# Deep-layer attention: how the additive window mask is placed in the two score banks, and the mask table behind it

A Trainium2 kernel in raw Bass, reviewed for correctness before it was run.

## The reference

~~~python
import numpy as np
import jax
import jax.numpy as jnp
def _softmax(x, axis=-1):
    return jax.nn.softmax(x, axis=axis)
def _gelu(x):
    return jax.nn.gelu(x, approximate=True)
def _silu(x):
    return jax.nn.silu(x)
def _sigmoid(x):
    return jax.nn.sigmoid(x)
def _layernorm(x, axis=-1, eps=1e-05):
    m = jnp.mean(x, axis=axis, keepdims=True)
    v = jnp.var(x, axis=axis, keepdims=True)
    return (x - m) / jnp.sqrt(v + eps)
def _scatter_add(tgt, idx, src, axis=0):
    return tgt.at[idx].add(src)
def _segment_sum(src, seg, n):
    return jax.ops.segment_sum(src, seg, n)
kernel_name = 'mk_seq_preln_d1_jaxref_r8_d6c5cf'
def setup_inputs(seed: int=0):
    np.random.seed(seed)
    _w = jnp.asarray
    def _L0_attn_setup():
        import jax, jax.numpy as jnp
        import numpy as np
        DIM = 128
        NUM_HEADS = 16
        HEAD_DIM = DIM // NUM_HEADS
        SCALE = HEAD_DIM ** (-0.5)
        WINDOW = 32
        EXT = WINDOW // 2
        B, N = (4, 512)
        def _local_attention(x, w_qkv, b_qkv, w_proj, b_proj):
            b, n, c = x.shape
            h, hd, w, e = (NUM_HEADS, HEAD_DIM, WINDOW, EXT)
            g = n // w
            kw_len = w + 2 * e
            qkv = (x @ w_qkv.T + b_qkv).reshape(b, n, 3, h, hd).transpose(2, 0, 3, 1, 4)
            q, k, v = (qkv[0], qkv[1], qkv[2])
            qw = q.reshape(b, h, g, w, hd)
            kp = jnp.pad(k, ((0, 0), (0, 0), (e, e), (0, 0)))
            vp = jnp.pad(v, ((0, 0), (0, 0), (e, e), (0, 0)))
            idx = jnp.arange(g)[:, None] * w + jnp.arange(kw_len)[None, :]
            kw = kp[:, :, idx]
            vw = vp[:, :, idx]
            dots = jnp.einsum('bhgqd,bhgkd->bhgqk', qw, kw) * SCALE
            pos = idx - e
            valid = (pos >= 0) & (pos < n)
            dots = jnp.where(valid[None, None, :, None, :], dots, -jnp.inf)
            attn = jax.nn.softmax(dots, axis=-1)
            out = jnp.einsum('bhgqk,bhgkd->bhgqd', attn, vw)
            out = out.reshape(b, h, n, hd).transpose(0, 2, 1, 3).reshape(b, n, c)
            return out @ w_proj.T + b_proj
        key = jax.random.key(seed)
        ks = jax.random.split(key, 5)
        x = jax.random.normal(ks[0], (B, N, DIM), dtype=jnp.float32)
        w_qkv = jax.random.normal(ks[1], (3 * DIM, DIM), dtype=jnp.float32) * 0.02
        b_qkv = jnp.zeros((3 * DIM,), dtype=jnp.float32)
        w_proj = jax.random.normal(ks[2], (DIM, DIM), dtype=jnp.float32) * 0.02
        b_proj = jnp.zeros((DIM,), dtype=jnp.float32)
        return {'x': x, 'w_qkv': w_qkv, 'b_qkv': b_qkv, 'w_proj': w_proj, 'b_proj': b_proj}
    _L0_attn_in = _L0_attn_setup()
    def _L0_ffn_setup():
        import jax, jax.numpy as jnp
        import numpy as np
        DIM = 128
        DEPTH = 6
        HEADS = 16
        DIM_HEAD = 64
        WINDOW = 32
        INNER = HEADS * DIM_HEAD
        DIM_INNER = int(DIM * 4 * 2 / 3)
        QK_SCALE = 8.0
        def shift_tokens(t):
            a, s = jnp.split(t, 2, -1)
            s = jnp.pad(s, ((0, 0), (1, 0), (0, 0)))[:, :-1]
            return jnp.concatenate([a, s], -1)
        def l2norm(t):
            return t / jnp.maximum(jnp.linalg.norm(t, axis=-1, keepdims=True), 1e-12)
        def rotate_half(x):
            x1, x2 = jnp.split(x, 2, -1)
            return jnp.concatenate([-x2, x1], -1)
        def rotary_tables(n):
            half = jnp.arange(0, DIM_HEAD, 2, dtype=jnp.float32)
            inv_freq = 1.0 / 10000.0 ** (half / DIM_HEAD)
            t = jnp.arange(n, dtype=jnp.float32)
            freqs = t[:, None] * inv_freq[None, :]
            freqs = jnp.concatenate([freqs, freqs], -1)
            base_scale = (half + 0.4 * DIM_HEAD) / (1.4 * DIM_HEAD)
            power = (t - n // 2) / (WINDOW // 2)
            scale = base_scale[None, :] ** power[:, None]
            scale = jnp.concatenate([scale, scale], -1)
            return (freqs, scale)
        def local_attention(q, k, v):
            b, h, n, d = q.shape
            w = WINDOW
            nw = n // w
            bq = q.reshape(b, h, nw, w, d)
            bk = k.reshape(b, h, nw, w, d)
            bv = v.reshape(b, h, nw, w, d)
            def look(t):
                p = jnp.pad(t, ((0, 0), (0, 0), (1, 0), (0, 0), (0, 0)))
                return jnp.concatenate([p[:, :, :nw], p[:, :, 1:]], axis=3)
            bk2, bv2 = (look(bk), look(bv))
            seq = jnp.arange(n).reshape(nw, w)
            seq_p = jnp.pad(seq, ((1, 0), (0, 0)), constant_values=-1)
            jt = jnp.concatenate([seq_p[:nw], seq_p[1:]], axis=1)
            it = seq[:, :, None]
            jb = jt[:, None, :]
            mask = (it < jb) | (it > jb + w) | (jb == -1)
            sim = jnp.einsum('bhwie,bhwje->bhwij', bq, bk2) * QK_SCALE
            sim = jnp.where(mask, -jnp.finfo(sim.dtype).max, sim)
            attn = jax.nn.softmax(sim, -1)
            out = jnp.einsum('bhwij,bhwje->bhwie', attn, bv2)
            return out.reshape(b, h, n, d)
        def attn_layer(x, Wqkv, qs, ksc, Wo):
            b, n, _ = x.shape
            qkv = x @ Wqkv
            q, k, v = jnp.split(qkv, 3, -1)
            sh = lambda t: t.reshape(b, n, HEADS, DIM_HEAD).transpose(0, 2, 1, 3)
            q, k, v = (sh(q), sh(k), sh(v))
            q = l2norm(q) * qs
            k = l2norm(k) * ksc
            freqs, scale = rotary_tables(n)
            cos, sin = (jnp.cos(freqs), jnp.sin(freqs))
            q = q * cos * scale + rotate_half(q) * sin * scale
            inv = 1.0 / scale
            k = k * cos * inv + rotate_half(k) * sin * inv
            out = local_attention(q, k, v)
            out = out.transpose(0, 2, 1, 3).reshape(b, n, INNER)
            return out @ Wo
        def ffn_layer(x, g, bln, W1, b1, W2, b2):
            mu = x.mean(-1, keepdims=True)
            var = ((x - mu) ** 2).mean(-1, keepdims=True)
            xn = (x - mu) / jnp.sqrt(var + 1e-05) * g + bln
            hg = xn @ W1 + b1
            a, gate = jnp.split(hg, 2, -1)
            return a * jax.nn.gelu(gate, approximate=False) @ W2 + b2
        key = jax.random.key(seed)
        ks = jax.random.split(key, 8)
        B, N = (2, 256)
        init = lambda k, shape: jax.random.normal(k, shape, jnp.float32) * 0.02
        return {'x': jax.random.normal(ks[0], (B, N, DIM), jnp.float32), 'Wqkv': init(ks[1], (DEPTH, DIM, 3 * INNER)), 'q_scale': jnp.ones((DEPTH, DIM_HEAD), jnp.float32), 'k_scale': jnp.ones((DEPTH, DIM_HEAD), jnp.float32), 'Wo': init(ks[2], (DEPTH, INNER, DIM)), 'ln_g': jnp.ones((DEPTH, DIM), jnp.float32), 'ln_b': jnp.zeros((DEPTH, DIM), jnp.float32), 'W1': init(ks[3], (DEPTH, DIM, 2 * DIM_INNER)), 'b1': jnp.zeros((DEPTH, 2 * DIM_INNER), jnp.float32), 'W2': init(ks[4], (DEPTH, DIM_INNER, DIM)), 'b2': jnp.zeros((DEPTH, DIM), jnp.float32)}
    _L0_ffn_in = _L0_ffn_setup()
    _d = {'L0_attn_x': _L0_attn_in['x'], 'L0_attn_w_qkv': _L0_attn_in['w_qkv'], 'L0_attn_b_qkv': _L0_attn_in['b_qkv'], 'L0_attn_w_proj': _L0_attn_in['w_proj'], 'L0_attn_b_proj': _L0_attn_in['b_proj'], 'L0_ffn_Wqkv': _L0_ffn_in['Wqkv'], 'L0_ffn_q_scale': _L0_ffn_in['q_scale'], 'L0_ffn_k_scale': _L0_ffn_in['k_scale'], 'L0_ffn_Wo': _L0_ffn_in['Wo'], 'L0_ffn_ln_g': _L0_ffn_in['ln_g'], 'L0_ffn_ln_b': _L0_ffn_in['ln_b'], 'L0_ffn_W1': _L0_ffn_in['W1'], 'L0_ffn_b1': _L0_ffn_in['b1'], 'L0_ffn_W2': _L0_ffn_in['W2'], 'L0_ffn_b2': _L0_ffn_in['b2']}
    _x0 = _d['L0_attn_x']
    _d['L0_attn_x'] = jax.random.normal(jax.random.fold_in(jax.random.key(seed), 1), (16, 256, 128), dtype=_x0.dtype)
    del _x0
    return _d
def reference(L0_attn_x, L0_attn_w_qkv, L0_attn_b_qkv, L0_attn_w_proj, L0_attn_b_proj, L0_ffn_Wqkv, L0_ffn_q_scale, L0_ffn_k_scale, L0_ffn_Wo, L0_ffn_ln_g, L0_ffn_ln_b, L0_ffn_W1, L0_ffn_b1, L0_ffn_W2, L0_ffn_b2):
    def _L0_attn_ref(x, w_qkv, b_qkv, w_proj, b_proj):
        import jax, jax.numpy as jnp
        import numpy as np
        DIM = 128
        NUM_HEADS = 16
        HEAD_DIM = DIM // NUM_HEADS
        SCALE = HEAD_DIM ** (-0.5)
        WINDOW = 32
        EXT = WINDOW // 2
        B, N = (4, 512)
        def _local_attention(x, w_qkv, b_qkv, w_proj, b_proj):
            b, n, c = x.shape
            h, hd, w, e = (NUM_HEADS, HEAD_DIM, WINDOW, EXT)
            g = n // w
            kw_len = w + 2 * e
            qkv = (x @ w_qkv.T + b_qkv).reshape(b, n, 3, h, hd).transpose(2, 0, 3, 1, 4)
            q, k, v = (qkv[0], qkv[1], qkv[2])
            qw = q.reshape(b, h, g, w, hd)
            kp = jnp.pad(k, ((0, 0), (0, 0), (e, e), (0, 0)))
            vp = jnp.pad(v, ((0, 0), (0, 0), (e, e), (0, 0)))
            idx = jnp.arange(g)[:, None] * w + jnp.arange(kw_len)[None, :]
            kw = kp[:, :, idx]
            vw = vp[:, :, idx]
            dots = jnp.einsum('bhgqd,bhgkd->bhgqk', qw, kw) * SCALE
            pos = idx - e
            valid = (pos >= 0) & (pos < n)
            dots = jnp.where(valid[None, None, :, None, :], dots, -jnp.inf)
            attn = jax.nn.softmax(dots, axis=-1)
            out = jnp.einsum('bhgqk,bhgkd->bhgqd', attn, vw)
            out = out.reshape(b, h, n, hd).transpose(0, 2, 1, 3).reshape(b, n, c)
            return out @ w_proj.T + b_proj
        return _local_attention(x, w_qkv, b_qkv, w_proj, b_proj)
    def _L0_ffn_ref(x, Wqkv, q_scale, k_scale, Wo, ln_g, ln_b, W1, b1, W2, b2):
        import jax, jax.numpy as jnp
        import numpy as np
        DIM = 128
        DEPTH = 6
        HEADS = 16
        DIM_HEAD = 64
        WINDOW = 32
        INNER = HEADS * DIM_HEAD
        DIM_INNER = int(DIM * 4 * 2 / 3)
        QK_SCALE = 8.0
        def shift_tokens(t):
            a, s = jnp.split(t, 2, -1)
            s = jnp.pad(s, ((0, 0), (1, 0), (0, 0)))[:, :-1]
            return jnp.concatenate([a, s], -1)
        def l2norm(t):
            return t / jnp.maximum(jnp.linalg.norm(t, axis=-1, keepdims=True), 1e-12)
        def rotate_half(x):
            x1, x2 = jnp.split(x, 2, -1)
            return jnp.concatenate([-x2, x1], -1)
        def rotary_tables(n):
            half = jnp.arange(0, DIM_HEAD, 2, dtype=jnp.float32)
            inv_freq = 1.0 / 10000.0 ** (half / DIM_HEAD)
            t = jnp.arange(n, dtype=jnp.float32)
            freqs = t[:, None] * inv_freq[None, :]
            freqs = jnp.concatenate([freqs, freqs], -1)
            base_scale = (half + 0.4 * DIM_HEAD) / (1.4 * DIM_HEAD)
            power = (t - n // 2) / (WINDOW // 2)
            scale = base_scale[None, :] ** power[:, None]
            scale = jnp.concatenate([scale, scale], -1)
            return (freqs, scale)
        def local_attention(q, k, v):
            b, h, n, d = q.shape
            w = WINDOW
            nw = n // w
            bq = q.reshape(b, h, nw, w, d)
            bk = k.reshape(b, h, nw, w, d)
            bv = v.reshape(b, h, nw, w, d)
            def look(t):
                p = jnp.pad(t, ((0, 0), (0, 0), (1, 0), (0, 0), (0, 0)))
                return jnp.concatenate([p[:, :, :nw], p[:, :, 1:]], axis=3)
            bk2, bv2 = (look(bk), look(bv))
            seq = jnp.arange(n).reshape(nw, w)
            seq_p = jnp.pad(seq, ((1, 0), (0, 0)), constant_values=-1)
            jt = jnp.concatenate([seq_p[:nw], seq_p[1:]], axis=1)
            it = seq[:, :, None]
            jb = jt[:, None, :]
            mask = (it < jb) | (it > jb + w) | (jb == -1)
            sim = jnp.einsum('bhwie,bhwje->bhwij', bq, bk2) * QK_SCALE
            sim = jnp.where(mask, -jnp.finfo(sim.dtype).max, sim)
            attn = jax.nn.softmax(sim, -1)
            out = jnp.einsum('bhwij,bhwje->bhwie', attn, bv2)
            return out.reshape(b, h, n, d)
        def attn_layer(x, Wqkv, qs, ksc, Wo):
            b, n, _ = x.shape
            qkv = x @ Wqkv
            q, k, v = jnp.split(qkv, 3, -1)
            sh = lambda t: t.reshape(b, n, HEADS, DIM_HEAD).transpose(0, 2, 1, 3)
            q, k, v = (sh(q), sh(k), sh(v))
            q = l2norm(q) * qs
            k = l2norm(k) * ksc
            freqs, scale = rotary_tables(n)
            cos, sin = (jnp.cos(freqs), jnp.sin(freqs))
            q = q * cos * scale + rotate_half(q) * sin * scale
            inv = 1.0 / scale
            k = k * cos * inv + rotate_half(k) * sin * inv
            out = local_attention(q, k, v)
            out = out.transpose(0, 2, 1, 3).reshape(b, n, INNER)
            return out @ Wo
        def ffn_layer(x, g, bln, W1, b1, W2, b2):
            mu = x.mean(-1, keepdims=True)
            var = ((x - mu) ** 2).mean(-1, keepdims=True)
            xn = (x - mu) / jnp.sqrt(var + 1e-05) * g + bln
            hg = xn @ W1 + b1
            a, gate = jnp.split(hg, 2, -1)
            return a * jax.nn.gelu(gate, approximate=False) @ W2 + b2
        for i in range(DEPTH):
            x = attn_layer(shift_tokens(x), Wqkv[i], q_scale[i], k_scale[i], Wo[i]) + x
            x = ffn_layer(shift_tokens(x), ln_g[i], ln_b[i], W1[i], b1[i], W2[i], b2[i]) + x
        return x
    x = L0_attn_x
    x = x + _L0_attn_ref(_layernorm(x, axis=-1), L0_attn_w_qkv, L0_attn_b_qkv, L0_attn_w_proj, L0_attn_b_proj)
    x = x + _L0_ffn_ref(_layernorm(x, axis=-1), L0_ffn_Wqkv, L0_ffn_q_scale, L0_ffn_k_scale, L0_ffn_Wo, L0_ffn_ln_g, L0_ffn_ln_b, L0_ffn_W1, L0_ffn_b1, L0_ffn_W2, L0_ffn_b2)
    return x
_drawn_inputs = setup_inputs
def setup_inputs(seed=0):
    import zlib
    import numpy as np
    out = dict(_drawn_inputs(seed))
    spreads = {'L0_attn_b_qkv': (0.0, 0.312),
     'L0_attn_b_proj': (0.0, 0.1),
     'L0_ffn_q_scale': (1.0, 0.6),
     'L0_ffn_k_scale': (1.0, 0.6),
     'L0_ffn_ln_g': (1.0, 0.6),
     'L0_ffn_ln_b': (0.0, 0.8),
     'L0_ffn_b1': (0.0, 0.8),
     'L0_ffn_b2': (0.0, 0.1)}
    factors = {'L0_attn_w_qkv': 8.0, 'L0_ffn_W1': 3.643, 'L0_ffn_W2': 3.567}
    for name, (base, spread) in spreads.items():
        noise = np.random.default_rng([zlib.crc32(name.encode()), seed]).standard_normal(out[name].shape)
        drawn = base * np.exp(spread * noise) if base else spread * noise
        out[name] = jnp.asarray(drawn.astype(out[name].dtype))
    for name, factor in factors.items():
        out[name] = (out[name] * factor).astype(out[name].dtype)
    return out
~~~

## The kernel before

This version passed the check below.

Parts that the change does not touch are left out, as marked.

~~~python
from contextlib import ExitStack
import numpy as np
import concourse.bass as bass
from concourse import mybir
ALU = mybir.AluOpType
ACT = mybir.ActivationFunctionType
F32 = mybir.dt.float32
BF16 = mybir.dt.bfloat16
I32 = mybir.dt.int32
AX_X = mybir.AxisListType.X
P = 128
SEQS, N_TOK, DIM = 16, 256, 128
TOKENS = SEQS * N_TOK
DEPTH = 6
HEADS, DIM_HEAD = 16, 64
INNER = HEADS * DIM_HEAD
DIM_INNER = int(DIM * 4 * 2 / 3)
HEAD_DIM0 = DIM // HEADS
SCALE0 = HEAD_DIM0 ** -0.5
QK_SCALE = 8.0
WINDOW = 32
BLOCK_Q = 64
BLOCK_K = BLOCK_Q + WINDOW
BLOCKS = N_TOK // BLOCK_Q
PADDED = N_TOK + WINDOW
QUADS = 8
UNIT = 512
UNITS = TOKENS // UNIT
LN_EPS = 1e-5
RSQRT_MAGIC = 1597463007.0
NEWTON_OPS = 11
PLACED = (48, 32)
PV_EXTRA = 6
FIRST_N = 2
F_CHUNKS = [(c * P, min(P, DIM_INNER - c * P)) for c in range(-(-DIM_INNER // P))]
NF = len(F_CHUNKS)
PAIRS = 4
WORK_BANKS = 3
WORK_RING = (
# ... lines 40 to 44 left out
PE_REACH = (-3, 2)
ACT_REACH = (-3, 2)
DVE_REACH = (-6, 2)
POOL_REACH = (-1, 2)
SP_REACH = (1, 1)
INSTANCES = DEPTH * SEQS
NORM_LAG = 3
STAGE = 512
STAGE_PIECES = 3 * INNER // STAGE
STAGE_FROM, SPLIT_FROM, LATE_AT, OUTER_AT = 0, 2, 11, 4
FIRST_STEPS = [
# ... lines 56 to 58 left out
STEPS = QUADS
EXP_LAG, PT_LAG, PV_LAG = 1, 2, 3
PROJECT_STEP = 3
INPUT_STEP = 4
DRAIN = PROJECT_STEP + 1
# ... lines 64 to 78 left out
def counts(e, n, pers):
    if isinstance(n, int):
        c = {per: n * per for per in pers}
    else:
        c = {per: (e.snap(n * per) if per > 1 else n) for per in pers}
    return c, {per: v - per for per, v in c.items()}, {per: v + per for per, v in c.items()}
def rsqrt_op(e, i, x, y, a, src, floor, scale):
# ... lines 86 to 97 left out
class AttentionSems:
    def __init__(self, ctx, nc, tag):
        def sem(name):
            return ctx.enter_context(nc.semaphore(f"{tag}_{name}"))
# ... lines 102 to 104 left out
        self.work_free = sem("work_free")
        self.scores = sem("scores")
        self.row_max = sem("row_max")
        self.neg_max = sem("neg_max")
# ... lines 109 to 117 left out
def pe_credit(e, g, s):
    e.sem_inc(s.work_full, FIRST_N * g.items)
    e.sem_inc(s.scores, FIRST_N * 8)
    e.sem_inc(s.pt_full, FIRST_N * 8)
    e.sem_inc(s.pv_full, FIRST_N * 8)
# ... lines 123 to 137 left out
def pe_item(e, g, s, b, item, c, nxt):
    kind, u = item
    j = g.index[item]
    bank = b.work[j % 3]
    before = g.order[j - 3]
    if before in g.dve_index:
        e.wait_ge(s.work_free, c[g.dves] + g.dve_index[before] + 1 - (g.dves if j < 3 else 0))
    else:
        e.wait_ge(s.work_read, c[g.acts] + g.act_index[before] + 1 - (g.acts if j < 3 else 0))
    if kind in ("Q", "K"):
        col = 0 if kind == "Q" else DIM
        tok = slice(g.lead, g.lead + N_TOK)
        mm = e.matmul(bank[:, 0:N_TOK], b.w0[:, col:col + P], b.x0[:, nxt, tok], start=True, stop=True)
    else:
        tok = slice(BLOCK_Q * u, BLOCK_Q * u + BLOCK_K)
        mm = e.matmul(bank[0:BLOCK_K, 0:DIM], b.x0[:, nxt, tok], b.w0[:, 2 * DIM:3 * DIM], start=True, stop=True)
    mm.then_inc(s.work_full, 1)
def pe_scores(e, g, s, b, m, c, par):
    t, row, rows, heads = quad_heads(g, m)
    bank = b.scores[m % 2]
    e.wait_ge(s.exps, c[8] + m - 1)
    if m == 0:
        e.wait_ge(s.work_read, c[g.acts] + g.acts)
    mask = b.maskb[:, t, :].unsqueeze(1).broadcast_to([P, 4, BLOCK_K])
    e.matmul(bank[:, 0:4 * BLOCK_K].rearrange("p (h k) -> p h k", h=4), b.identb[:, :], mask,
             start=True, stop=False, skip_group_check=True)
    r = slice(row, row + rows)
    for j, (slot, _) in enumerate(heads):
        for k in range(2):
            blk = 2 * t + k
            qs = slice(P * t + BLOCK_Q * k, P * t + BLOCK_Q * (k + 1))
            ks = slice(BLOCK_Q * blk, BLOCK_Q * blk + BLOCK_K)
            out = bank[64 * k:64 * k + 64, BLOCK_K * j:BLOCK_K * (j + 1)]
            last = e.matmul(out, b.q0[r, par, slot, qs], b.k0[r, par, ks], start=False, stop=j == 3, skip_group_check=True)
    last.then_inc(s.scores, 1)
def pe_transpose_probs(e, g, s, b, m, c):
    e.wait_ge(s.probs, c[8] + m + 1)
# ... lines 175 to 180 left out
def pe_values(e, g, s, b, m, c, par):
# ... lines 182 to 189 left out
    for k in range(2):
        for j in range(4):
            for quad, t, row, rows, heads in pair:
                slot, h = heads[j]
                blk = 2 * t + k
# ... lines 195 to 203 left out
def lagging(m, lag, c, cp, par, prev, cur):
    if m >= lag:
        return (m - lag, c, par) if cur else None
    return (m - lag + QUADS, cp, 1 - par) if prev else None
def pe_slot(e, g, s, b, n, par, prev, cur, nxt):
    c, cp, cn = counts(e, n, (g.items, g.acts, g.dves, 8, 4, 2, g.outs, 1))
    for m in range(STEPS if cur else DRAIN):
        places = FIRST_STEPS[m] if nxt else ([], [], [])
        if nxt and m == 0:
            e.wait_ge(s.x_hi, cn[2] + 2)
# ... lines 214 to 239 left out
def act_item(e, g, s, b, item, c, nxt):
    kind, u = item
    j = g.index[item]
    bank = b.work[j % 3]
    if kind == "V0":
        return
    e.wait_ge(s.work_full, c[g.items] + j + 1)
    if kind == "Q":
        for r in range(4):
            op = e.activation(b.q0[:, nxt, r, :], bank[:, 0:N_TOK], ACT.Identity, bias=b.qbias[:, r:r + 1],
                              scale=b.rowmask[:, r:r + 1])
        op.then_inc(s.work_read, 1)
    else:
        e.activation(b.k0[:, nxt, g.lead:g.lead + N_TOK], bank[:, 0:N_TOK], ACT.Identity, bias=b.qkb[:, 1:2]).then_inc(s.work_read, 1)
def first_values(v, par, blk):
    flat = v[:, par, blk, 0:4 * (DIM + HEAD_DIM0)].rearrange("p (r x) -> p r x", r=4)
    return flat[:, :, 0:128].rearrange("p r (g y) -> p r g y", g=4)[:, :, :, 0:HEAD_DIM0]
def act_exp(e, g, s, b, m, c, par):
    t, row, rows, heads = quad_heads(g, m)
    e.wait_ge(s.neg_max, c[8] + m + 1)
    e.wait_ge(s.pt_full, c[8] + m - 3)
    for j, (_, h) in enumerate(heads):
        op = e.activation(b.probs[:, m % 4, j, :], b.scores[m % 2][:, BLOCK_K * j:BLOCK_K * (j + 1)], ACT.Exp,
                          bias=b.nmax0[:, m % 2, j:j + 1], scale=SCALE0, accum_out=b.den0[:, m % 4, j:j + 1])
    op.then_inc(s.exps, 1)
# ... lines 265 to 273 left out
def out_number(g, quad):
    return quad // g.quads_per_out if (quad + 1) % g.quads_per_out == 0 else None
def act_slot(e, g, s, b, n, seq, par, prev, cur, nxt, with_input):
    c, cp, cn = counts(e, n, (g.items, g.acts, g.dves, 8, 4, 2, g.outs, 1, 2 * NEWTON_OPS))
    for m in range(STEPS if cur else DRAIN):
        places = FIRST_STEPS[m] if nxt else ([], [], [])
        quad = lagging(m, EXP_LAG, c, cp, par, prev, cur)
        if quad:
# ... lines 282 to 303 left out
def dve_item(e, g, s, b, item, c, nxt):
    kind, u = item
    j = g.index[item]
    bank = b.work[j % 3]
# ... lines 308 to 312 left out
def dve_max(e, g, s, b, m, c, par):
    t, row, rows, heads = quad_heads(g, m)
    e.wait_ge(s.scores, c[8] + m + 1)
    e.tensor_reduce(b.rmax[:, m % 2, :], b.scores[m % 2][:, 0:4 * BLOCK_K].rearrange("p (h k) -> p h k", h=4),
                    AX_X, ALU.max).then_inc(s.row_max, 1)
    e.wait_ge(s.row_max, c[8] + m + 1)
# ... lines 319 to 326 left out
def dve_slot(e, g, s, b, n, seq, par, prev, cur, nxt):
    c, cp, cn = counts(e, n, (g.items, g.acts, g.dves, 8, g.outs, 1))
    for m in range(STEPS if cur else DRAIN):
        if cur:
            dve_max(e, g, s, b, m, c, par)
        quad = lagging(m, EXP_LAG, c, cp, par, prev, cur)
        if quad:
            dve_recip(e, g, s, b, quad[0], quad[1])
        for place in FIRST_STEPS[m] if nxt else ():
            for item in place:
                dve_item(e, g, s, b, item, cn, 1 - par)
# ... lines 338 to 344 left out
def pool_normalise(e, g, s, b, m, c):
    e.wait_ge(s.recip, c[8] + m + 1)
    p = b.probs[:, m % 4, :, :]
    e.tensor_tensor(p, p, b.rden0[:, m % 4, :].unsqueeze(2).broadcast_to([P, 4, BLOCK_K]), ALU.mult).then_inc(s.probs, 1)
def pool_slot(e, g, s, b, n, prev, cur):
    c, cp, _ = counts(e, n, (8,))
    for m in range(STEPS if cur else DRAIN):
        quad = lagging(m, EXP_LAG, c, cp, 0, prev, cur)
        if quad:
# ... lines 354 to 373 left out
class DeepSems:
    def __init__(self, ctx, nc):
        def sem(name):
            return ctx.enter_context(nc.semaphore(f"deep_{name}"))
# ... lines 378 to 390 left out
        self.scaled = sem("scaled")
        self.scores = sem("scores")
        self.neg_max = sem("neg_max")
        self.shifted = sem("shifted")
# ... lines 395 to 429 left out
def pe_deep_credit(e, s):
    e.sem_inc(s.pj_full, FIRST_N * 8)
    e.sem_inc(s.t_full, FIRST_N * 8)
    e.sem_inc(s.v_full, FIRST_N * 4)
    e.sem_inc(s.scores, FIRST_N * PAIRS)
    e.sem_inc(s.shifted, FIRST_N * PAIRS)
    e.sem_inc(s.pt_full, FIRST_N * PAIRS)
# ... lines 437 to 476 left out
DEEP_PERS = (1, 2, NF, 4, 8, NEWTON_OPS) + PLACED
# ... lines 478 to 488 left out
def deep_slots(reach, slot):
    low, high = reach
    for k in range(-high, INSTANCES - low):
        slot(spots(k))
def ring_place(kind, i):
    return next(j for j, item in enumerate(WORK_RING) if item[:2] == (kind, i))
def pe_wait_bank(e, s, at, kind, i):
    j, size = ring_place(kind, i), len(WORK_RING)
    for back in range(WORK_BANKS, 4 * size, WORK_BANKS):
        slots = 0 if j >= back else 1 + (back - j - 1) // size
        user, u, ahead = WORK_RING[(j - back) % size]
        if at(ahead, slots).ok:
# ... lines 501 to 513 left out
            elif user == "up":
                e.wait_ge(s.ff_gated, c[NF] + (u + 1))
            else:
                e.wait_ge(s.ff_residual, c[1] + 1)
            return
def work_bank(b, kind, i):
    return b.work[ring_place(kind, i) % WORK_BANKS]
def three_products(e, out, x_parts, w_parts):
    (xh, xl), (wh, wl) = x_parts, w_parts
    e.matmul(out, xh, wh, start=True, stop=False)
    e.matmul(out, xh, wl, start=False, stop=False)
    return e.matmul(out, xl, wh, start=False, stop=True)
def pe_project_in(e, s, b, at, ahead, u):
    k = at(ahead)
    if not k.ok:
        return
    pe_wait_bank(e, s, at, "pj", u)
    t, isq, half = u // 4, (u // 2) % 2, u % 2
    tok = slice(WINDOW + P * t, WINDOW + P * (t + 1))
    col = (0 if isq else INNER) + 512 * half
    w = slice(col, col + 512)
    if u == 0:
        e.wait_ge(s.x_lo, k.c[2] + 2)
        if k.opens:
            e.wait_ge(s.att_ready, k.layer + 1)
    three_products(e, work_bank(b, "pj", u)[:, :], (b.xh[:, k.par, tok], b.xl[:, k.par, tok]),
                   (b.wh[k.layer % 2][:, w], b.wl[k.layer % 2][:, w])).then_inc(s.pj_full, 1)
def pe_values_in(e, s, b, at, ahead, i):
    k = at(ahead)
    if not k.ok:
        return
    pe_wait_bank(e, s, at, "v", i)
    t, half = divmod(i, 2)
    tok = slice(WINDOW + P * t, WINDOW + P * (t + 1))
    col = 2 * INNER + 512 * half
    w = slice(col, col + 512)
    if i == 0:
        e.wait_ge(s.x_lo, k.c[2] + 2)
        if k.opens:
            e.wait_ge(s.att_ready, k.layer + 1)
    three_products(e, work_bank(b, "v", i)[:, :], (b.xh[:, k.par, tok], b.xl[:, k.par, tok]),
                   (b.wh[k.layer % 2][:, w], b.wl[k.layer % 2][:, w])).then_inc(s.v_full, 1)
def pe_transpose(e, s, b, at, ahead, u):
    k = at(ahead)
    if not k.ok:
        return
    pe_wait_bank(e, s, at, "t", u)
    e.wait_ge(s.scaled, k.c[8] + (u + 1))
    for q in range(4):
        mm = e.transpose(work_bank(b, "t", u)[:, P * q:P * (q + 1)], b.rot[:, u, P * q:P * (q + 1)], b.ident[:, :])
    mm.then_inc(s.t_full, 1)
def pe_scores_of(e, s, b, at, ahead, p):
    k = at(ahead)
    if not k.ok:
        return
    t, half = divmod(p, 2)
    e.wait_ge(s.exps, k.c[4] + p)
    if half == 0:
        e.wait_ge(s.t_copied, k.c[8] + (4 * t + 4))
    mask = b.maskb[:, 2 + t, :].unsqueeze(1).broadcast_to([P, 4, BLOCK_K])
    for parity in range(2):
        e.matmul(b.scores[parity][:, 0:4 * BLOCK_K].rearrange("p (h k) -> p h k", h=4), b.identb[:, :], mask,
                 start=True, stop=False, skip_group_check=True)
    for j in range(4):
        for blk_half, parity in ((0, 0), (1, 1), (0, 1), (1, 0)):
            r = slice(64 * parity, 64 * parity + 64)
            blk, slot = 2 * t + blk_half, 4 * half + j
            mm = e.matmul(b.scores[parity][64 * blk_half:64 * blk_half + 64, BLOCK_K * j:BLOCK_K * (j + 1)],
                          b.q[r, slot, BLOCK_Q * blk:BLOCK_Q * (blk + 1)],
                          b.k[r, k.par, slot, BLOCK_Q * blk:BLOCK_Q * blk + BLOCK_K], start=False, stop=False,
                          skip_group_check=True)
    mm.then_inc(s.scores, 1)
def pe_shift(e, s, b, at, ahead, p):
    k = at(ahead)
    if not k.ok:
        return
    e.wait_ge(s.neg_max, k.c[4] + (p + 1))
    for parity in range(2):
        shift = b.nmax[:, p % 2, 4 * parity:4 * parity + 4].unsqueeze(2).broadcast_to([P, 4, BLOCK_K])
        mm = e.matmul(b.scores[parity][:, 0:4 * BLOCK_K].rearrange("p (h k) -> p h k", h=4), b.identb[:, :], shift,
                      start=False, stop=True, skip_group_check=True)
    mm.then_inc(s.shifted, 1)
def pe_transpose_probs_of(e, s, b, at, ahead, p):
    k = at(ahead)
    if not k.ok:
        return
    e.wait_ge(s.probs, k.c[4] + (p + 1))
    e.wait_ge(s.pt_copied, k.c[4] + p)
    for parity in range(2):
        for j in range(4):
            mm = e.transpose(b.pt[parity][0:BLOCK_K, P * j:P * (j + 1)], b.deep_probs[:, p % 2, 4 * parity + j, :], b.ident[:, :])
    mm.then_inc(s.pt_full, 1)
def pe_values_of(e, s, b, at, ahead, p):
    k = at(ahead)
    if not k.ok:
        return
    t, half = divmod(p, 2)
    e.wait_ge(s.pt_copied, k.c[4] + (p + 1))
    e.wait_ge(s.out_copied, k.c[4] + p)
    if half == 0:
        e.wait_ge(s.v_placed[t], k.c[PLACED[t]] + PLACED[t])
    for j in range(4):
        for blk_half in range(2):
            for parity in range(2):
                h, r = 8 * half + 2 * j + parity, slice(64 * parity, 64 * parity + 64)
                col = P * j + BLOCK_Q * blk_half
                mm = e.matmul(b.out[r, col:col + BLOCK_Q], b.v[:, k.par, 2 * t + blk_half, DIM_HEAD * h:DIM_HEAD * (h + 1)],
                              b.deep_ptf[:, p % 2, 512 * parity + col:512 * parity + col + BLOCK_Q], start=True, stop=True)
    mm.then_inc(s.pv_full, 1)
def pe_project_out(e, s, b, at, ahead):
    k = at(ahead)
    if not k.ok:
# ... lines 626 to 651 left out
def act_copy_t(e, s, b, at, ahead, u):
# ... lines 653 to 657 left out
    if isq and half == 0:
        e.wait_ge(s.scores, k.c[4] + (2 * t + 2 - PAIRS))
    if u == 0:
        e.wait_ge(s.scores, k.c[4] - PAIRS)
    src = work_bank(b, "t", u)[:, :].rearrange("p (h t) -> p h t", h=4)
    slots = slice(4 * half, 4 * half + 4)
    if isq:
        dst = b.q[:, slots, P * t:P * (t + 1)]
    else:
        dst = b.k[:, k.par, slots, WINDOW + P * t:WINDOW + P * (t + 1)]
    e.activation(dst, src, ACT.Copy).then_inc(s.t_copied, 1)
# ... lines 669 to 710 left out
def dve_rope(e, s, b, at, ahead, u):
# ... lines 712 to 714 left out
    t, isq = u // 4, (u // 2) % 2
    first = 0 if isq else 2
    table = b.table[k.layer % 2]
    pj = work_bank(b, "pj", u)[:, :].rearrange("p (h s d) -> p h s d", h=8, s=2)
    cos = table[:, t, first, :].rearrange("p (s d) -> p s d", s=2).unsqueeze(1).broadcast_to([P, 8, 2, 32])
    sin = table[:, t, first + 1, :].rearrange("p (s d) -> p s d", s=2).unsqueeze(1).broadcast_to([P, 8, 2, 32])
    e.wait_ge(s.sq_summed, k.c[8] + (u + 1))
    e.wait_ge(s.rotated, k.c[8] + (u - 1))
# ... lines 723 to 742 left out
def dve_max_of(e, s, b, at, ahead, p):
    k = at(ahead)
    if not k.ok:
        return
    e.wait_ge(s.scores, k.c[4] + (p + 1))
    e.wait_ge(s.shifted, k.c[4] + (p - 1))
    e.tensor_reduce(b.nmax[:, p % 2, :].rearrange("p (b h) -> p b h", b=2),
# ... lines 750 to 766 left out
def pool_input_of(e, s, b, at, ahead):
    k = at(ahead)
    if not k.ok:
        return
    for i, (r, d) in enumerate([(slice(0, 64), 0), (slice(64, P), 1)]):
        e.wait_ge(s.x_hi, k.c[2] + (i + 1))
        if i == 1:
# ... lines 774 to 784 left out
def pool_scale(e, s, b, at, ahead, u):
# ... lines 786 to 791 left out
    col = 2 * HEADS * t + HEADS * isq + 8 * half
    r = b.rs[:, col:col + 8].unsqueeze(2).broadcast_to([P, 8, DIM_HEAD])
    v = b.rot[:, u, :].rearrange("p (h d) -> p h d", h=8)
    e.tensor_tensor(v, v, r, ALU.mult).then_inc(s.scaled, 1)
def pool_normalise_of(e, s, b, at, ahead, p):
# ... lines 797 to 800 left out
    probs = b.deep_probs[:, p % 2, :, :]
    e.tensor_tensor(probs, probs, b.rden[:, p % 2, :].unsqueeze(2).broadcast_to([P, 8, BLOCK_K]), ALU.mult).then_inc(s.probs, 1)
def sp_place_values(e, s, b, at, ahead):
    k = at(ahead)
# ... lines 805 to 831 left out
def pe_ff_rstd(e, s, b, at, ahead):
# ... lines 833 to 837 left out
    for t in range(2):
        col = 4 * HEADS + t
        mm = e.matmul(work_bank(b, "rb", 0)[:, P * t:P * (t + 1)], b.rs[:, col:col + 1].broadcast_to([P, P]), b.ident[:, :],
                      start=True, stop=True)
    mm.then_inc(s.ff_rstd, 1)
# ... lines 843 to 929 left out
def dve_ff_residual(e, s, b, at, ahead):
# ... lines 931 to 933 left out
    e.wait_ge(s.ff_down, k.c[1] + 1)
    cols = slice(k.seq * N_TOK, (k.seq + 1) * N_TOK)
    x = b.X[:, cols]
    e.scalar_tensor_tensor(x, work_bank(b, "dn", 0)[:, 0:N_TOK], b.vecs[:, k.layer, 8:9], x, ALU.add, ALU.add).then_inc(s.ff_residual, 1)
def dve_outer(e, s, b, at, ahead):
# ... lines 939 to 942 left out
    if k.opens:
        e.wait_ge(s.outer_loaded, 16)
    cols = slice(k.seq * N_TOK, (k.seq + 1) * N_TOK)
    e.tensor_tensor(b.outer[:, cols], b.outer[:, cols], b.X[:, cols], ALU.add).then_inc(s.summed, 1)
def sp_stage_attention(e, s, b, layer, i):
# ... lines 948 to 954 left out
def pool_split_attention(e, s, b, layer, i):
# ... lines 956 to 965 left out
    if i == STAGE_PIECES - 1:
        e.wait_ge(s.scales_loaded, 16 * (layer + 1))
        e.wait_ge(s.att_split, number + 1)
        e.tensor_tensor(b.table[layer % 2], b.rope, b.qks_sb[:, :, :].unsqueeze(1).broadcast_to([P, 2, 4, DIM_HEAD]),
                        ALU.mult).then_inc(s.att_ready, 1)
def sp_late_weights(e, s, b, layer):
# ... lines 972 to 1152 left out
class NormSems:
    def __init__(self, ctx, nc, tag):
        def sem(name):
            return ctx.enter_context(nc.semaphore(f"{tag}_{name}"))
# ... lines 1157 to 1175 left out
def stats_pe(e, s, b, base):
    for u in range(UNITS + 1):
# ... lines 1178 to 1183 left out
        if u >= 1:
            e.wait_ge(s.squares, base + u)
            for t in range(4):
                v = 4 * (u - 1) + t
                mm = e.matmul(variances(b, 0 if u - 1 < UNITS // 2 else 1)[:, v:v + 1], b.sqc[:, (u - 1) % 2, P * t:P * (t + 1)], b.inv_dim[:, 0:1],
                              start=True, stop=True)
            mm.then_inc(s.variance, 1)
# ... lines 1191 to 1205 left out
        rstd_dve(e, s, b, base, base_newton, 1, i)
def rstd_dve(e, s, b, base, base_newton, half, i):
    cols = slice(2 * UNITS * half, 2 * UNITS * (half + 1))
    e.wait_ge(s.newton, base_newton + (NEWTON_OPS + 1) * half + i)
    if i == 0:
        e.wait_ge(s.variance, base + UNITS // 2 * (half + 1))
        e.tensor_scalar(b.var[:, cols], variances(b, half)[:, cols], LN_EPS, None, ALU.add).then_inc(s.newton, 1)
    else:
        rsqrt_op(e, i - 1, b.nx[:, cols], b.rstd[:, cols], b.na[:, cols], b.var[:, cols], 0.0, 1.0).then_inc(s.newton, 1)
def norm_dve_diag(e, s, b, base, base_newton, u, par):
    e.wait_ge(s.newton, base_newton)
    e.wait_ge(s.rstd, base - 1)
    e.tensor_tensor(b.diag[:, par, :, :], b.ident[:, :].unsqueeze(1).broadcast_to([P, 4, P]),
                    b.rstd[:, bass.ds(u * 4, 4)].unsqueeze(2).broadcast_to([P, 4, P]), ALU.mult).then_inc(s.diag, 1)
def norm_pe(e, s, b, base, par):
    e.wait_ge(s.diag, base + 1)
    e.wait_ge(s.normed, base - 1)
    e.matmul(b.bank[7 * par][:, :], b.ones[:, :], b.diag[:, par, :, :].rearrange("p a b -> p (a b)"), start=True, stop=True).then_inc(s.rstd, 1)
def norm_dve(e, s, b, base, u, par, dst):
    e.wait_ge(s.rstd, base + 1)
    e.tensor_tensor(unit(dst, u), unit(b.xc, u), b.bank[7 * par][:, :], ALU.mult).then_inc(s.normed, 1)
def build(nc, x_t, w0, wo0, vec0, vbias, masks, ident, inv_dim, ones, rope, rowmask, wqkv, qks, wo, w1, w2, vecs, out_t):
    with ExitStack() as ctx:
        def sb(name, shape, dt=F32):
            return ctx.enter_context(nc.sbuf_tensor(name, shape, dt))
        def sem(name):
            return ctx.enter_context(nc.semaphore(name))
        b = Buffers()
        banks = {i: ctx.enter_context(nc.psum_tensor(f"bank{i}", [P, 512], F32)) for i in (0, 1, 2, 7)}
        score_pair = ctx.enter_context(nc.psum_tensor("bank34", [P, 1024], F32))
        b.pt_pair = ctx.enter_context(nc.psum_tensor("bank56", [P, 1024], F32))
        for i, pair_of in ((3, score_pair), (5, b.pt_pair)):
            banks[i], banks[i + 1] = pair_of[:, 0:512], pair_of[:, 512:1024]
        b.bank = [banks[i] for i in range(8)]
        b.work, b.scores, b.pt, b.out = b.bank[0:3], b.bank[3:5], b.bank[5:7], b.bank[7]
        b.score_pair = score_pair[:, :].rearrange("p (b c) -> p b c", b=2)[:, :, 0:4 * BLOCK_K]
        b.X = sb("x_stream", [P, TOKENS])
        wpair = [sb(f"weights_{k}", [P, 4 * INNER]) for k in range(2)]
        b.wh = [w[:, 0:3 * INNER // 2].bitcast(BF16) for w in wpair]
        b.wl = [w[:, 3 * INNER // 2:3 * INNER].bitcast(BF16) for w in wpair]
        b.wo = [w[:, 3 * INNER:4 * INNER].rearrange("p (c d) -> p c d", c=INNER // P) for w in wpair]
        b.outer, b.X1 = wpair[0], wpair[1]
        b.stage = sb("stage", [P, 2, STAGE])
        wffn = [sb(f"wffn_{k}", [P, 2 * DIM_INNER + NF * DIM]) for k in range(2)]
        b.w1 = [w[:, 0:2 * DIM_INNER] for w in wffn]
        b.w2 = [w[:, 2 * DIM_INNER:].rearrange("p (c d) -> p c d", c=NF) for w in wffn]
        w0_sb = sb("w_first", [P, 4 * DIM])
        b.w0, b.wo0 = w0_sb[:, 0:3 * DIM], w0_sb[:, 3 * DIM:]
        b.ident, b.inv_dim, b.ones = sb("ident", [P, P]), sb("inv_dim", [P, P]), sb("ones", [P, P])
        b.identb = sb("identb", [P, P], BF16)
        maskf = wffn[0][:, 0:5 * BLOCK_K].rearrange("p (m k) -> p m k", m=5)
        b.maskb = sb("maskb", [P, 5, BLOCK_K], BF16)
        rope_sb = sb("rope", [P, 2, 4, DIM_HEAD])
        b.rope = rope_sb[:, :, :, :]
        b.qks_sb = sb("qks", [P, 4, DIM_HEAD])
        b.table = [sb(f"table_{k}", [P, 2, 4, DIM_HEAD])[:, :, :, :] for k in range(2)]
        b.rowmask = sb("rowmask", [P, 4])
        b.qkb = sb("bias0", [P, 3])
        b.vbias = sb("vbias0", [BLOCK_K, DIM])
        b.vecs = sb("vecs", [P, DEPTH, 9])
        qbuf = sb("qbuf", [P, 8 * N_TOK])
        kbuf = sb("kbuf", [P, 2 * 8 * PADDED])
        vbuf = sb("vbuf", [P, 2 * BLOCKS * INNER])
        b.q = qbuf[:, :].rearrange("p (s t) -> p s t", s=8)
        b.k = kbuf[:, :].rearrange("p (a s t) -> p a s t", a=2, s=8)
        b.v = vbuf[0:BLOCK_K, :].rearrange("p (a s t) -> p a s t", a=2, s=BLOCKS)
        b.q0 = qbuf[:, 0:2 * 4 * N_TOK].rearrange("p (a s t) -> p a s t", a=2, s=4)
        b.k0 = kbuf[:, 0:2 * PADDED].rearrange("p (a t) -> p a t", a=2)
        rotbuf = sb("rotbuf", [P, 8 * 512])
        b.rot = rotbuf[:, :].rearrange("p (s d) -> p s d", s=8)
        mbuf = sb("mbuf", [P, 4 * 512])
        m4 = mbuf[:, :].rearrange("p (k s d) -> p k s d", k=2, s=2)
        b.m1, b.m2 = m4[:, 0], m4[:, 1]
        b.sq = sb("sq", [P, 2, 512])
        b.ss, b.rs = sb("ss", [P, 4 * HEADS + 2]), sb("rs", [P, 4 * HEADS + 2])
        b.nx, b.na = sb("newton_x", [P, 4 * HEADS + 2]), sb("newton_a", [P, 4 * HEADS + 2])
        b.rmax, b.nmax0 = sb("rmax", [P, 2, 4]), sb("nmax0", [P, 2, 4])
        b.nmax = sb("nmax", [P, 2, 8], BF16)
        b.den0, b.rden0 = sb("den0", [P, 4, 4]), sb("rden0", [P, 4, 4])
        b.den, b.rden = sb("den", [P, 2, 8]), sb("rden", [P, 2, 8])
        b.probs = sb("probs", [P, 4, 4, BLOCK_K])
        b.deep_probs = b.probs[:, :, :, :].rearrange("p (a c) h k -> p a (c h) k", a=2)
        b.ptf = sb("probs_t", [BLOCK_K, 4, 512])
        b.deep_ptf = b.ptf[:, :, :].rearrange("p (a c) t -> p a (c t)", a=2)
        b.vstage = sb("v_stage", [P, 2, INNER])
        otbuf = sb("outs_t", [P, 8 * N_TOK])
        b.ot8 = otbuf[:, :].rearrange("p (c t) -> p c t", c=8)
        b.ot = otbuf[:, 0:N_TOK]
        xbuf = sb("inputs", [P, 2 * PADDED])
        b.xh, b.xl = (xbuf[:, PADDED * k:PADDED * (k + 1)].bitcast(BF16).rearrange("p (a t) -> p a t", a=2)
                      for k in range(2))
        b.x0 = xbuf[:, :].rearrange("p (a t) -> p a t", a=2)
        b.qbias = sb("qbias0", [P, 4])
        def pair(a, at, n=2):
            return a[:, at:at + n * UNIT].rearrange("p (s t) -> p s t", s=n)
        b.xc = vbuf[:, 0:TOKENS]
        b.sqc = pair(qbuf, 2 * UNIT)
        b.diag = pair(mbuf, 2 * UNIT).rearrange("p s (a t) -> p s a t", a=4)
        b.ff_xs = sb("ff_xs", [P, N_TOK])
        b.ff_xc, b.ff_xn, b.ff_ge = (sb(f"ff_{n}", [P, 2, N_TOK]) for n in ("xc", "xn", "ge"))
        b.ff_h, b.ff_sq = sb("ff_h", [P, NF, N_TOK]), sb("ff_sq", [P, N_TOK])
        b.var, b.rstd = sb("var", [P, 4 * UNITS]), sb("rstd", [P, 4 * UNITS])
# ... lines 1308 to 1311 left out
        loads = [(b.X1[:, :], x_t), (b.ident[:, :], ident), (b.inv_dim[:, :], inv_dim), (b.ones[:, :], ones),
                 (maskf[:, :, :], masks), (rope_sb[:, :, :, :], rope), (b.rowmask[:, :], rowmask), (b.qkb[:, :], vec0),
                 (b.vbias[:, :], vbias), (b.vecs[:, :, :], vecs), (b.w0, w0), (b.wo0, wo0)]
        with nc.Block() as block:
# ... lines 1316 to 1324 left out
            def _(dve):
                dve.wait_ge(loaded, 16 * len(loads))
                dve.tensor_copy(b.identb[:, :], b.ident[:, :])
                dve.tensor_copy(b.maskb[:, :, :], maskf)
                dve.tensor_tensor(b.qbias[:, :], b.rowmask[:, :], b.qkb[:, 0:1].broadcast_to([P, 4]), ALU.mult)
        def layer_norm(tag, with_split):
            s = NormSems(ctx, nc, tag)
# ... lines 1332 to 1373 left out
                dve.memset(vbuf[:, :], 0.0)
        s0 = AttentionSems(ctx, nc, "first")
        with nc.Block() as block:
            @block.tensor
            def _(pe):
                pe_credit(pe, g0, s0)
                pe_attention(pe, g0, s0, b, FIRST_N)
            @block.scalar
            def _(act):
                act_credit(act, g0, s0)
                act_attention(act, g0, s0, b, FIRST_N)
            @block.vector
            def _(dve):
                dve_credit(dve, g0, s0)
                dve_attention(dve, g0, s0, b, FIRST_N)
            @block.gpsimd
            def _(pool):
                pool_credit(pool, g0, s0)
                pool_attention(pool, g0, s0, b, FIRST_N)
        layer_norm("ln1", True)
        with nc.Block() as block:
            @block.sync
            def _(sp):
                sp_deep_credit(sp, s1)
                sp.wait_ge(s1.outer_stored, 16)
                sp_deep_layers(sp, s1, b)
                for q in range(SEQS):
                    sp.wait_ge(s1.summed, q + 1)
                    sp.dma_start(out_t[:, N_TOK * q:N_TOK * (q + 1)], b.outer[:, N_TOK * q:N_TOK * (q + 1)]).then_inc(s1.stored, 16)
                sp.wait_ge(s1.stored, 16 * SEQS)
            @block.tensor
            def _(pe):
                pe_deep_credit(pe, s1)
                pe_deep_layers(pe, s1, b)
            @block.scalar
            def _(act):
                act_deep_credit(act, s1)
                act_deep_layers(act, s1, b)
            @block.vector
            def _(dve):
                dve_deep_credit(dve, s1)
                dve_deep_layers(dve, s1, b)
            @block.gpsimd
            def _(pool):
                pool_deep_credit(pool, s1)
                pool_deep_layers(pool, s1, b)
def constants():
    f = np.float32
    big = -1e30
    q, k = np.arange(BLOCK_Q)[:, None], np.arange(BLOCK_K)[None, :]
    masks = np.zeros((P, 5, BLOCK_K), f)
    for t in range(2):
        for half in range(2):
            blk = 2 * t + half
            rows = slice(64 * half, 64 * half + 64)
            pos = 64 * blk + k - 16
            lo = 32 * (q // 32)
            ok = (k >= lo) & (k < lo + 64) & (pos >= 0) & (pos < N_TOK)
            masks[rows, t] = np.where(ok, 0.0, big)
            i, j = 64 * blk + q, 64 * blk + k - 32
            same = (j // 32 == i // 32) | (j // 32 == i // 32 - 1)
            ok = same & (j >= 0) & (i >= j) & (i <= j + 32)
            masks[rows, 2 + t] = np.where(ok, 0.0, big)
    half = np.arange(0, DIM_HEAD, 2, dtype=f)
    inv_freq = (f(1.0) / f(10000.0) ** (half / f(DIM_HEAD))).astype(f)
    t = np.arange(N_TOK, dtype=f)
    freqs = t[:, None] * inv_freq[None, :]
    base = ((half + f(0.4 * DIM_HEAD)) / f(1.4 * DIM_HEAD)).astype(f)
    power = (t - N_TOK // 2) / f(WINDOW // 2)
    scale = (base[None, :].astype(np.float64) ** power[:, None]).astype(f)
    cos, sin = np.cos(freqs.astype(np.float64)), np.sin(freqs.astype(np.float64))
    tabs = []
    for sc in (scale.astype(np.float64) * QK_SCALE, 1.0 / scale.astype(np.float64)):
        tabs.append(np.concatenate([cos * sc, cos * sc], 1))
        tabs.append(np.concatenate([-sin * sc, sin * sc], 1))
    rope = np.stack(tabs, 1).astype(f).reshape(2, P, 4, DIM_HEAD).transpose(1, 0, 2, 3)
    rowmask = (np.arange(P)[:, None] % 32 // HEAD_DIM0 == np.arange(4)[None, :]).astype(f)
    return masks, np.eye(P, dtype=f), np.full((P, P), 1.0 / DIM, f), np.ones((P, P), f), rope, rowmask
def kernel(L0_attn_x, L0_attn_w_qkv, L0_attn_b_qkv, L0_attn_w_proj, L0_attn_b_proj, L0_ffn_Wqkv,
           L0_ffn_q_scale, L0_ffn_k_scale, L0_ffn_Wo, L0_ffn_ln_g, L0_ffn_ln_b, L0_ffn_W1, L0_ffn_b1,
           L0_ffn_W2, L0_ffn_b2):
    import concourse.bacc as bacc
    from concourse.bass_utils import run_bass_kernel_spmd
    def arr(a):
        return np.ascontiguousarray(np.asarray(a))
    masks, ident, inv_dim, ones, rope, rowmask = constants()
    x = arr(L0_attn_x)
    bq = arr(L0_attn_b_qkv)
    qs, ks = arr(L0_ffn_q_scale), arr(L0_ffn_k_scale)
    swap = np.roll(np.arange(DIM_HEAD), DIM_HEAD // 2)
    qks = np.stack([qs, qs[:, swap], ks, ks[:, swap]], 1)[:, None]
    b1 = arr(L0_ffn_b1)
    b1p = np.zeros((DEPTH, 2, NF * P), b1.dtype)
    b1p[:, :, :DIM_INNER] = b1.reshape(DEPTH, 2, DIM_INNER)
    w2 = arr(L0_ffn_W2)
    w2p = np.zeros((DEPTH, NF * P, DIM), w2.dtype)
    w2p[:, :DIM_INNER] = w2
    vecs = np.concatenate([arr(L0_ffn_ln_g)[:, None], arr(L0_ffn_ln_b)[:, None],
                           b1p.reshape(DEPTH, 2 * NF, P), arr(L0_ffn_b2)[:, None]], 1)
    arrays = {
        "x_t": x.reshape(TOKENS, DIM).T, "w0": arr(L0_attn_w_qkv).T, "wo0": arr(L0_attn_w_proj).T,
        "vec0": np.stack([bq[:DIM], bq[DIM:2 * DIM], arr(L0_attn_b_proj)], 1),
        "vbias": np.broadcast_to(bq[2 * DIM:], (BLOCK_K, DIM)), "masks": masks, "ident": ident,
        "inv_dim": inv_dim, "ones": ones, "rope": rope, "rowmask": rowmask, "wqkv": arr(L0_ffn_Wqkv),
        "qks": np.broadcast_to(qks, (DEPTH, P, 4, DIM_HEAD)), "wo": arr(L0_ffn_Wo), "w1": arr(L0_ffn_W1),
        "w2": w2p, "vecs": vecs.transpose(2, 0, 1),
    }
    arrays = {k: np.ascontiguousarray(v) for k, v in arrays.items()}
    nc = bacc.Bacc("TRN2", target_bir_lowering=False, num_devices=1)
    args = {k: nc.dram_tensor(f"in_{k}", v.shape, mybir.dt.from_np(v.dtype), kind="ExternalInput").ap()
            for k, v in arrays.items()}
    out = nc.dram_tensor("out_t", (DIM, TOKENS), F32, kind="ExternalOutput").ap()
    build(nc, **args, out_t=out)
    r = run_bass_kernel_spmd(nc, [{f"in_{k}": v for k, v in arrays.items()}], core_ids=[0])
    return r.results[0]["out_t"].T.reshape(x.shape)
~~~

## The change

Each pair of score banks in the deep attention used to be opened by two full-array identity matmuls that wrote the window mask over all 128 partitions. The change opens the banks with four 64×64 matmuls instead, in the same order and on the same array tiles as the score products that follow, so that mask and score work can overlap on separate quarters of the tensor engine. A row half of the array can only read its own 64 partitions. The mask table therefore grows from five to six entries, with entries 4 and 5 holding the two deep masks with their halves exchanged.

~~~diff
--- before.py
+++ after.py
@@ -569,11 +569,13 @@
     t, half = divmod(p, 2)
     e.wait_ge(s.exps, k.c[4] + p)
     if half == 0:
         e.wait_ge(s.t_copied, k.c[8] + (4 * t + 4))
-    mask = b.maskb[:, 2 + t, :].unsqueeze(1).broadcast_to([P, 4, BLOCK_K])
-    for parity in range(2):
-        e.matmul(b.scores[parity][:, 0:4 * BLOCK_K].rearrange("p (h k) -> p h k", h=4), b.identb[:, :], mask,
+    for blk_half, parity in ((0, 0), (1, 1), (0, 1), (1, 0)):
+        r, c = slice(64 * parity, 64 * parity + 64), slice(64 * blk_half, 64 * blk_half + 64)
+        kind = 2 if blk_half == parity else 4
+        mask = b.maskb[r, kind + t, :].unsqueeze(1).broadcast_to([64, 4, BLOCK_K])
+        e.matmul(b.scores[parity][c, 0:4 * BLOCK_K].rearrange("p (h k) -> p h k", h=4), b.identb[r, r], mask,
                  start=True, stop=False, skip_group_check=True)
     for j in range(4):
         for blk_half, parity in ((0, 0), (1, 1), (0, 1), (1, 0)):
             r = slice(64 * parity, 64 * parity + 64)
@@ -1252,10 +1254,10 @@
         w0_sb = sb("w_first", [P, 4 * DIM])
         b.w0, b.wo0 = w0_sb[:, 0:3 * DIM], w0_sb[:, 3 * DIM:]
         b.ident, b.inv_dim, b.ones = sb("ident", [P, P]), sb("inv_dim", [P, P]), sb("ones", [P, P])
         b.identb = sb("identb", [P, P], BF16)
-        maskf = wffn[0][:, 0:5 * BLOCK_K].rearrange("p (m k) -> p m k", m=5)
-        b.maskb = sb("maskb", [P, 5, BLOCK_K], BF16)
+        maskf = wffn[0][:, 0:6 * BLOCK_K].rearrange("p (m k) -> p m k", m=6)
+        b.maskb = sb("maskb", [P, 6, BLOCK_K], BF16)
         rope_sb = sb("rope", [P, 2, 4, DIM_HEAD])
         b.rope = rope_sb[:, :, :, :]
         b.qks_sb = sb("qks", [P, 4, DIM_HEAD])
         b.table = [sb(f"table_{k}", [P, 2, 4, DIM_HEAD])[:, :, :, :] for k in range(2)]
@@ -1420,9 +1422,9 @@
 def constants():
     f = np.float32
     big = -1e30
     q, k = np.arange(BLOCK_Q)[:, None], np.arange(BLOCK_K)[None, :]
-    masks = np.zeros((P, 5, BLOCK_K), f)
+    masks = np.zeros((P, 6, BLOCK_K), f)
     for t in range(2):
         for half in range(2):
             blk = 2 * t + half
             rows = slice(64 * half, 64 * half + 64)
@@ -1433,8 +1435,9 @@
             i, j = 64 * blk + q, 64 * blk + k - 32
             same = (j // 32 == i // 32) | (j // 32 == i // 32 - 1)
             ok = same & (j >= 0) & (i >= j) & (i <= j + 32)
             masks[rows, 2 + t] = np.where(ok, 0.0, big)
+            masks[64 - 64 * half:128 - 64 * half, 4 + t] = masks[rows, 2 + t]
     half = np.arange(0, DIM_HEAD, 2, dtype=f)
     inv_freq = (f(1.0) / f(10000.0) ** (half / f(DIM_HEAD))).astype(f)
     t = np.arange(N_TOK, dtype=f)
     freqs = t[:, None] * inv_freq[None, :]
~~~

## The check

The check is the build for the chip, then a run in the instruction-level simulator with its race detector on. The run must end, and the outputs must be finite and agree with the reference within bounds. The ways it can end:

A. it passes
B. a data race: two accesses to the same memory (SBUF, PSUM or DRAM) that nothing orders, a PSUM bank conflict among them
C. a semaphore race: a wait that different increments can meet, or an increment or clear that is not ordered with a wait and can change what the wait sees
D. deadlock or hang: instructions wait on each other for ever, whether the build finds the cycle, the simulator stops, or the run times out
E. NaN or inf turns up in an output or on the way
F. wrong values: finite, but they differ from the reference by more than the check allows
G. a read of memory that was never written or still holds another tile's data, or an access out of bounds
H. the build refuses the kernel: no space, an operand or instruction that the hardware rules do not allow, or a check of the builder such as low-precision accumulation
I. the chip stops the program with an error

## The review, before the run

**Mask layout (highest risk).** A matmul with `b.identb[r, r]` and `b.maskb[r, kind + t, :]` gives `out[m] = mask[64*parity + m]`. Output half `blk_half` needs the rows written by `masks[rows, 2 + t]` with `half = blk_half`.
- When `blk_half == parity`, kind 2 reads exactly those rows.
- For (0,1), kind 4 reads partitions 64–127 of entry 4+t. `masks[64 - 64 * half:128 - 64 * half, 4 + t]` filled these from half 0.
- For (1,0), it reads partitions 0–63, filled from half 1.
- All four cases are right for t = 0 and t = 1, and the largest index is 5 of 6.

**PSUM written-bits.** This is where a split opening could go wrong. Each bank now gets two `start=True` matmuls, (0,0) then (1,0) for bank 0, and (1,1) then (0,1) for bank 1. The second must not clear the first's bits, or the scores would overwrite the mask. The Trainium skill's PSUM page says the clear covers the bank only on the 32-partition quadrants that the matmul writes. The halves 0–63 and 64–127 are whole, disjoint quadrants. All four openings also precede every score matmul on the in-order tensor queue. Columns 0:384 are opened in all four regions, so `start=False` scores and the full-height shift in `pe_shift` accumulate as before.

**Row tiles and banks.** `scores[parity]` is written only from row half `parity`, in masks and scores alike. Two row tiles never write one bank during this phase. The full-array shift comes later, behind `neg_max`; tiled work followed by full-array work was already present.

**Reuse of the score banks.** `e.wait_ge(s.exps, k.c[4] + p)` still stands before the first opening, so the exponentials of pair p−1 have left both banks. DVE's max waits on `scores`. The only increment in `pe_scores_of` is still `mm.then_inc(s.scores, 1)` on the last score matmul: one per pair, with unchanged counts. Matmuls complete in program order, so it covers the new ones.

**Operands.**
- Stationary and moving operands both start at partition 64·parity; the output starts at 64·blk_half. The existing score products use the same four tile positions.
- The stationary slice is 64×64 bf16, the moving one 64×(4·96) and the output 64×384 fp32, within one bank.
- Mixing bf16 mask products with fp32 score products in one bank is old behaviour.
- The names `r`, `c` and `kind` are local. `k.c` is an attribute and is not shadowed; `r` is assigned again in the score loop.

**Staging and initialisation.** `maskf` covers 576 of the 1066 columns of `wffn[0]`. The load and `dve.tensor_copy(b.maskb[:, :, :], maskf)` both use the new shape, and the copy follows `dve.wait_ge(loaded, 16 * len(loads))`. No other listed load writes `wffn[0]`. All six entries are written, so nothing reads NaN fill.

**SBUF space.** `maskb` grows from 960 to 1152 bytes per partition. Adding up the visible allocations gives about 208,700 bytes. Against about 208 KiB (about 212,800) that leaves about 4 KiB, less whatever the few omitted allocation lines take.

**Numerics.** Each output still has one nonzero identity term and the rest zero products. −1e30 is finite in bf16. The mask values reaching PSUM are the same as before.

**Least trusted place.** Entry 4 of the table used to be all zeros and now holds a mask. Apart from the new openings' `4 + t`, the visible readers use `t` and `2 + t` only. An omitted reader that relied on entry 4 as a zero tile would now give wrong values, but no visible code suggests one. Second is whether the simulator limits the start clear to the written partitions.

Chances: A 90%, B 1%, C 0.5%, D 0.5%, E 0.5%, F 4%, G 0.5%, H 2.5%, I 0.5%.

Forecast: A.

## The result

The version passed the check. It also gave the right result on a Trainium2 chip.

## An earlier try

An earlier version of this change failed with a data race:

~~~text
PsumBankConflict: PSUM bank conflict (core 0): PE WRITE(bank34) and the earlier PE WRITE(bank34) both use PSUM bank 5, partitions 64-95, and nothing orders them: the earlier instruction is PE instruction #2975 and engine PE is only synchronized with PE instructions through #2963. PSUM collision: two Tensor Engine matmuls from different row tiles (stationary operands at SBUF partitions 0 and 64, tiling mode 64x64) write the same PSUM bank quadrant (partitions 64-127 and 64-127) without ordering. The PE array runs different row tiles of one tiling mode concurrently; on trn2 this is NRT error 1004 (PSUM_COLLISION) at 4 or more fp32 columns per matmul and silently wrong sums at 1-2 columns. Order the two with a semaphore wait, or put them on different banks. (neuron-cc's scheduler fences such pairs, in a pass concourse does not run; Tile serializes the accesses to each PSUM bank.)
Prior Instruction I-4277 :  PE Matmult out=[dt.float32@bank34_set+66048:[[1024, 64], [1, 384]]] in=[dt.bfloat16@maskb_set+384:[[576, 64], [0, 4], [1, 96]], dt.bfloat16@identb_set:[[128, 64], [1, 64]]] start_tensor_calc=True stop_tensor_calc=False tile_size=(64, 64) tile_position=(0, 64) 
[cut]
~~~

From that version to this one:

~~~diff
--- before.py
+++ after.py
@@ -565,21 +565,21 @@
 def pe_scores_of(e, s, b, at, ahead, p):
     k = at(ahead)
     if not k.ok:
         return
     t, half = divmod(p, 2)
     e.wait_ge(s.exps, k.c[4] + p)
     if half == 0:
         e.wait_ge(s.t_copied, k.c[8] + (4 * t + 4))
     for blk_half, parity in ((0, 0), (1, 1), (0, 1), (1, 0)):
-        half_of = (blk_half + parity) % 2
-        r, c = slice(64 * half_of, 64 * half_of + 64), slice(64 * blk_half, 64 * blk_half + 64)
-        mask = b.maskb[r, 2 + 2 * parity + t, :].unsqueeze(1).broadcast_to([64, 4, BLOCK_K])
+        r, c = slice(64 * parity, 64 * parity + 64), slice(64 * blk_half, 64 * blk_half + 64)
+        kind = 2 if blk_half == parity else 4
+        mask = b.maskb[r, kind + t, :].unsqueeze(1).broadcast_to([64, 4, BLOCK_K])
         e.matmul(b.scores[parity][c, 0:4 * BLOCK_K].rearrange("p (h k) -> p h k", h=4), b.identb[r, r], mask,
                  start=True, stop=False, skip_group_check=True)
     for j in range(4):
         for blk_half, parity in ((0, 0), (1, 1), (0, 1), (1, 0)):
             r = slice(64 * parity, 64 * parity + 64)
             blk, slot = 2 * t + blk_half, 4 * half + j
             mm = e.matmul(b.scores[parity][64 * blk_half:64 * blk_half + 64, BLOCK_K * j:BLOCK_K * (j + 1)],
                           b.q[r, slot, BLOCK_Q * blk:BLOCK_Q * (blk + 1)],
                           b.k[r, k.par, slot, BLOCK_Q * blk:BLOCK_Q * blk + BLOCK_K], start=False, stop=False,
~~~

## Which parts matter

Each of these was run through the same check:

- the change without its part at lines 573 to 575 (from `mask = b.maskb[:, 2 + t, :].unsqueeze(1).broadcast_to([P, 4, BLOCK_K])`) of the kernel before: passed the check
- the change without its part at lines 1256 to 1257 (from `maskf = wffn[0][:, 0:5 * BLOCK_K].rearrange("p (m k) -> p m k", m=5)`) of the kernel before: was refused by the build ("AssertionError: in_.size() = 73728, out.size() = 61440 in_.shape = (128, 6, 96), out.shape = (128, 5, 96) /   line 1489, in kernel: build(nc, **args, out_t=out) /   line 1318, in build: @block.sync")
- the change without its part at lines 1424 to 1424 (from `masks = np.zeros((P, 5, BLOCK_K), f)`) of the kernel before: was refused by the build ("IndexError: index 5 is out of bounds for axis 1 with size 5 /   line 1462, in kernel: masks, ident, inv_dim, ones, rope, rowmask = constants() /   line 1439, in constants: masks[64 - 64 * half:128 - 64 * half, 4 + t] = masks[rows, 2 + t]")

## Why

**One row tile per bank.** This place decided between the earlier try and this version. In `pe_scores_of` the score products for `parity` take their operands from `r = slice(64 * parity, 64 * parity + 64)` and write `b.scores[parity]`. The four opening matmuls now choose `r` by the same expression, so during this phase each bank is written from one row half only. The Trainium skill's PSUM page says different row tiles may not write one bank at the same time.

The earlier try chose the row half by `half_of = (blk_half + parity) % 2` and the table entry by `2 + 2 * parity + t`. Its mask values were the same. For (0,0) and (0,1) the row half equalled `64 * parity`. For (1,1) it was 0 while the scores use 64, and for (1,0) it was 64 while the scores use 0.

The detector reported the first of these cases. The prior instruction reads `maskb_set+384`, which is entry 4 (4 × 96) from partition 0. It writes `bank34_set+66048`, which is partition 64 (64 × 1024) plus 512 columns, that is `scores[1]`. This is the (1,1) opening with t = 0. The later instruction is cut from the message. In the code, a write to that bank half by a 64×64 tile from SBUF partition 64 is a (1,1) score product.

**Mask values.** Output half `blk_half` needs the rows stored for `half = blk_half`. With the row half fixed by `parity`, (0,0) and (1,1) read entry `2 + t`. The crossed cases read `4 + t`, which `masks[64 - 64 * half:128 - 64 * half, 4 + t] = masks[rows, 2 + t]` fills with the halves exchanged. Without that line the crossed quarters would be opened with zeros and their scores left unmasked (not run).

**Two openings with `start=True` per bank.** Bank 0 is opened by (0,0) and (1,0), bank 1 by (1,1) and (0,1). The Trainium skill's PSUM page says such a start clears bits only on the 32-partition quadrants written, and 0–63 and 64–127 are disjoint whole quadrants. All openings precede the `for j in range(4)` loop. An opening issued after scores of its own half would overwrite them (not run).

**Neighbouring phases.** `e.wait_ge(s.exps, k.c[4] + p)` holds the openings until the previous pair has been read. The full-array `pe_shift` waits on `neg_max`, which lies behind `scores`. The single `mm.then_inc(s.scores, 1)` per pair is unchanged.

**The table.** Three sizes must agree: the host array, `maskf` and `maskb`.
- With the five-entry SBUF views kept, the build refused: 73728 elements against 61440.
- With the five-entry host array kept, Python stopped with an index error on entry 5.
- With only the old full-array opening kept, the larger table passed. So a filled entry 4 did not make any reader of the mask fail the check.

**Not settled.** No timing is shown, so whether the openings and scores overlap in practice is open. Which of the two t = 0 pairs first raised the conflict in the earlier try is not shown. The reported conflict covers (1,1); that (1,0) would also have conflicted follows from the code but was not reported separately.

## On a chip

A simulator pass leaves open whether two column tiles of one row half really share a bank safely on silicon, and whether the start clear on silicon stops at the quadrants written. Here the result shown says that the version also gave the right result on a Trainium2 chip, which supports both for that run. Nothing shown gives the speed.

## The review in hindsight

The forecast was right. The deciding step was "`scores[parity]` is written only from row half `parity`, in masks and scores alike." That is the property the earlier try lacked. The race detector's message demands less: it objects to two row tiles on one bank quadrant with nothing to order them.

The review settled the mask values and the row tiles as separate questions. This matters because the earlier try had correct mask values by its code, and its reported failure was in the tiles.

The "least trusted place", a possible reader of entry 4 as zeros, was a fair doubt given the omitted lines. The run with the old opening and the larger table passed, so it is closed. The second doubt, how far the start clear reaches, is closed by the passing run.

B got 1%. The number fits the code as written, since that step had been checked. The choice of row half is still a place where a small slip turns into a bank conflict, as the earlier try shows.

## What to carry to other kernels

When a full-array matmul is split into array tiles, list for every PSUM bank and quadrant the SBUF start partition of each matmul that writes it, including the ones that accumulate later. Two different row tiles of one tiling mode on one bank quadrant without a wait or an explicit drain to order them are a conflict even when every value is right and program order looks safe. Different row tiles on different quadrants of one bank deserve the same check. If the data then sits on the wrong partitions for the required row tile, store a second copy with the halves exchanged, and grow the host array and the on-chip views together.
